# A change to a kernel

A Trainium2 kernel in Tile for eight cores. Each change is traced through the code before it is run; then its result is given, and at the end why.

## The kernel

This version passes the check below.

~~~python
import numpy as np
import ml_dtypes
from contextlib import ExitStack
from concourse import mybir, bass
BF = mybir.dt.bfloat16
F32 = mybir.dt.float32
AF = mybir.ActivationFunctionType
ALU = mybir.AluOpType
AX = mybir.AxisListType
R8 = ("core_a", "core_b", "hbm")
GROUPS = [list(range(8))]
EPS = 1e-5
SC = 1.0 / float(np.sqrt(512.0))
def input_shard_spec():
    return {
        "ctx_1024": (None, R8, None),
        "L0_xattn_Wk_s": (None, R8),
        "L0_xattn_Wq_s": (None, R8),
        "L0_xattn_Wv_s": (R8, None),
        "L0_xattn_Wv_c": (R8, None),
        "L0_xattn_Wg": (R8, None),
        "L0_attn_Wq": (None, R8),
        "L0_attn_Wk": (None, R8),
        "L0_attn_Wv": (None, R8),
        "L0_attn_bq": (R8,),
        "L0_attn_bk": (R8,),
        "L0_attn_bv": (R8,),
        "L0_ffn_shared_gate_w": (None, R8),
        "L0_ffn_shared_up_w": (None, R8),
        "L0_ffn_shared_down_w": (R8, None),
        "L0_ffn_routed_gate_w": (R8, None, None),
        "L0_ffn_routed_up_w": (R8, None, None),
        "L0_ffn_routed_down_w": (R8, None, None),
    }
def _tables():
    p = np.arange(128)
    ident = np.eye(128)
    avg = np.full((128, 128), 1.0 / 512.0)
    neg = np.where(p[None, :] > p[:, None], 1e30, 0.0)
    upper = (p[:, None] < p[None, :]).astype(np.float64)
    ones = np.ones((128, 128))
    sel_o = (p[:, None] % 16 == np.arange(16)[None, :]).astype(np.float64)
    sel_f = np.concatenate(
        [(np.arange(32)[None, :] == 16 * a + p[:, None] % 16) for a in range(2)], 1
    ).astype(np.float64)
    pair = np.zeros((128, 32))
    pair[np.arange(64), np.arange(64) // 2] = 0.5
    irow = np.zeros((128, 32))
    irow[0] = 256.0 * (np.arange(32) - 64)
    tb = np.concatenate([avg, 0 * avg, neg, upper, ones, sel_o, sel_f, pair, irow, np.full((128, 1), 1.0 / 32), np.zeros((128, 1))], 1)
    s = np.arange(128)
    tf = np.zeros((8, 128, 160), np.float32)
    for r in range(8):
        tf[r, :, :128] = ((4 * r + s // 32) * 256 + s % 32 - 64 * 256)[None, :]
        tf[r, :, 128:] = (np.arange(32) - 64)[None, :]
    return ident.astype(ml_dtypes.bfloat16), tb.astype(ml_dtypes.bfloat16), tf
def kernel(tc, ins, outs):
    nc = tc.nc
    ident_np, tb_np, tf_np = _tables()
    ident_d = nc.inline_tensor(ident_np, name="c_ident")
    tb_d = nc.inline_tensor(tb_np, name="c_tb")
    tf_d = nc.inline_tensor(tf_np, name="c_tf")
    X = lambda n: ins["L0_xattn_" + n]
    A = lambda n: ins["L0_attn_" + n]
    Fw = lambda n: ins["L0_ffn_" + n]
    ctx_d = ins["ctx_1024"][0]
    x_d = ins["x"][0]
    es = ExitStack()
    sb = es.enter_context(tc.sbuf_pool(name="sb", bufs=1))
    ps = es.enter_context(tc.psum_pool(name="ps", bufs=1))
    ov = es.enter_context(tc.sbuf_pool(name="ov", bufs=1))
    BASE = {"1": 0, "2": 33280, "3": 33280 + 25600, "4": 33280 + 51200}
    LIM = {"1": 33280, "2": 25600, "3": 25600, "4": 16384}
    used = {}
    def T(shape, dt, name, reg=None):
        if reg is None:
            return sb.tile(shape, dt, name=name)
        size = int(np.prod(shape[1:])) * (4 if dt == F32 else 2)
        off = used.get(reg, 0)
        used[reg] = off + (size + 31) // 32 * 32
        assert used[reg] <= LIM[reg[0]], (reg, used[reg])
        return ov.tile(shape, dt, name=name, offset=BASE[reg[0]] + off)
    def acc(name, shape=(128, 512), dt=F32, tag="acc"):
        return ps.tile(list(shape), dt, name=name, tag=tag, bufs=2)
    def tpt(name, shape=(128, 1024), dt=BF):
        return ps.tile(list(shape), dt, name=name, tag="tp", bufs=2)
    def smt(name, shape, dt=F32):
        return ps.tile(list(shape), dt, name=name, tag="sm", bufs=2)
    chain = []
    def load(out, in_, throttle=0, after=None):
        i = nc.sync.dma_start(out=out, in_=in_)
        if after is not None:
            tc.add_manual_dep(
                i.ins,
                after.ins.name,
                mybir.DependencyInfo(mybir.DependencyClass.Sync, mybir.DependencyReason.DATA),
                reason="order",
            )
        if throttle and len(chain) >= throttle:
            tc.add_manual_dep(
                i.ins,
                chain[-throttle].ins.name,
                mybir.DependencyInfo(mybir.DependencyClass.Sync, mybir.DependencyReason.DATA),
                reason="throttle",
            )
        chain.append(i)
        return i
    def coll(o, i, stream, **kw):
        with tc.collective(replica_groups=GROUPS, shared_outs=[o], sems=1, stream=stream) as cc:
            inc = cc.remote_dma_broadcast_einops(o, i, remote_sem=cc.sems[0], **kw)
            cc.wait_inc(cc.sems[0], inc, acquire=[o])
    mm = nc.tensor.matmul
    V = nc.vector
    S = nc.scalar
    warm = T([128, 512], BF, "warm")
    V.memset(warm[:], 0.0)
    tiny = T([128, 1], F32, "tiny")
    epsc = T([128, 1], F32, "epsc")
    nc.gpsimd.memset(epsc[:], EPS)
    nc.scalar.preload_act_table_set("natural_log_exp_and_others")
    S.activation(out=tiny[:], in_=epsc[:], func=AF.Ln)
    es.enter_context(tc.manual_schedule(engines={mybir.EngineType.PE, mybir.EngineType.SP}))
    wps = smt("wps", (128, 512))
    for j in range(9):
        mm(wps[:], warm[:, 0:128], warm[:], start=True, stop=True)
    ident = T([128, 128], BF, "ident")
    x_sb = T([128, 2, 512], BF, "x_sb")
    wqc = T([128, 4, 512], BF, "wqc", "1")
    wkc = T([128, 4, 512], BF, "wkc", "1")
    ctxT = T([128, 4, 3136], BF, "ctxT", "1")
    ctx = T([128, 25, 512], BF, "ctx", "2")
    Ssb = T([128, 25, 256], F32, "Ssb", "3")
    wks = T([128, 4, 64], BF, "wks")
    wqs = T([128, 4, 65], BF, "wqs")
    rows = T([4, 128], BF, "rows")
    rows2 = T([4, 128], BF, "rows2")
    rows3 = T([4, 128], BF, "rows3")
    brow = T([1, 3, 512], BF, "brow")
    tb = T([128, 786], BF, "tb")
    tf = T([128, 160], F32, "tf")
    x_own = T([32, 512], BF, "x_own")
    ctxr = T([64, 512], BF, "ctxr")
    wv = T([64, 2048], BF, "wv")
    xv = x_d.rearrange("(s a t) h -> a s t h", s=8, a=2)
    def load_ctx(p, after=None, throttle=0):
        load(
            ctx[:, 2 * p:2 * p + 2, :],
            ctx_d[0:3072, :].rearrange("(p a) h -> p a h", p=128)[:, 2 * p:2 * p + 2, :],
            throttle, after,
        )
    load(x_sb[:, 0, :], xv[0])
    load(x_sb[:, 1, :], xv[1])
    load(wks[:], X("Wk_s").rearrange("(k p) c -> p k c", p=128))
    wqv = X("Wq_c").rearrange("(k p) c -> p k c", p=128)
    load(wqc[:, 0:2, :], wqv[:, 0:2, :])
    load(ident[:], ident_d[:, :])
    load(wqc[:, 2:4, :], wqv[:, 2:4, :])
    load(rows[0:4, :], X("bq_c").rearrange("(k p) -> k p", p=128))
    load_ctx(0)
    load_ctx(1)
    load_ctx(2)
    load_ctx(3)
    avg = tb[:, 0:128]
    neg = tb[:, 128:384]
    upper = tb[:, 384:512]
    ones = tb[:, 512:640]
    sel_o = tb[:, 640:656]
    sel_f = tb[:, 656:720].rearrange("p (a c) -> p a c", a=2)
    pair = tb[:, 720:752]
    irow = tb[0:1, 752:784]
    c32 = tb[:, 784:785]
    def rsqrt(t, n):
        S.activation(out=t, in_=t, func=AF.Ln, bias=epsc[0:n])
        return S.activation(out=t, in_=t, func=AF.Exp, scale=-0.5)
    kz = [T([128, 256], BF, "kz%d" % h) for h in range(2)]
    nc.gpsimd.memset(kz[0][64:128, :], 0.0)
    nc.gpsimd.memset(kz[1][0:64, :], 0.0)
    def ln_tok(out, in_, tag):
        st = T([128, 6], F32, "st" + tag)
        mv = T([128, 2], F32, "mv" + tag)
        V.bn_stats(out=st[:], in_=in_)
        V.bn_aggr(out=mv[:], in_=st[:])
        rs = T([128, 1], F32, "rs" + tag)
        S.activation(out=rs[:], in_=mv[:, 1:2], func=AF.Ln, bias=epsc[:])
        S.activation(out=rs[:], in_=rs[:], func=AF.Exp, scale=-0.5)
        V.tensor_scalar(out=out, in0=in_, scalar1=mv[:, 0:1], scalar2=rs[:], op0=ALU.subtract, op1=ALU.mult)
    def fold_mm(pt, wa, wb, os):
        for o in os:
            for h in range(4):
                mm(pt[:, h, :], wa[:, o, 128 * h:128 * h + 128], wb[:, o, :], start=(o == 0 and h == 0), stop=(o == 3 and h == 3))
    xn = T([128, 2, 512], BF, "xn")
    xnT = T([128, 4, 256], BF, "xnT")
    cols = T([128, 16], F32, "cols")
    colb = T([128, 16], BF, "colb")
    H0 = 6
    nm = [T([128, 2], F32, "nm%d" % j) for j in range(2)]
    O = [[acc("O%d" % a, tag="O") for a in range(2)], None]
    Pt = {}
    def perm(ap, k):
        return ap.rearrange("p (c k) -> p k c", k=4)[:, k]
    def rows_of(p):
        return (128, 2) if p < 12 else (64, 1)
    def do_T(p, eng):
        n2 = 2 if p < 12 else 1
        rowsn = 128 if p < 12 else 64
        tp = tpt("tpc%d" % p, (128, 2, 4, 128))
        for tt in range(n2):
            for k in range(4):
                nc.tensor.transpose(
                    tp[:, tt, k, 0:rowsn], perm(ctx[0:rowsn, 2 * p + tt, :], k), ident[0:rowsn, 0:rowsn]
                )
        if p < 12:
            o = ctxT[:, :, 256 * p:256 * p + 256].rearrange("p k (t c) -> p t k c", t=2)
            i = tp[:]
        else:
            o = ctxT[:, :, 3072:3136]
            i = tp[:, 0, :, 0:64]
        if eng == "a":
            S.copy(out=o, in_=i)
        else:
            V.tensor_copy(out=o, in_=i)
    M2 = T([128, 2, 256], F32, "M2")
    Mb = T([128, 256], BF, "Mb")
    mq = [T([128, 2], F32, "mq%d" % j) for j in range(2)]
    dg = T([128, 2, 128], BF, "dg")
    Rb = T([128, 256], F32, "Rb")
    Lh = T([128, 2, 256], BF, "Lh")
    Ll = T([128, 2, 256], BF, "Ll")
    def do_S(p, e=None):
        n, nt = rows_of(p)
        sp = acc("sp%d" % p, (128, 2, 256))
        for tt in range(nt):
            for k in range(4):
                c0 = 128 * (2 * p + tt)
                mm(sp[0:n, tt, :], ctxT[:, k, c0:c0 + n], QT[:, k, :], start=(k == 0), stop=(k == 3))
        S.copy(out=Ssb[0:n, 2 * p:2 * p + nt, :], in_=sp[0:n, 0:nt, :])
        if e is not None:
            E_sub(e)
        if p in (0, H0):
            return
        prev = Ssb[:, 2 * p - 2:2 * p, :] if p in (1, H0 + 1) else M2[0:n, 0:nt, :]
        V.tensor_tensor(out=M2[0:n, 0:nt, :], in0=prev, in1=Ssb[0:n, 2 * p:2 * p + nt, :], op=ALU.max)
        if e is not None:
            E_exp(e)
    def max_merge():
        V.tensor_tensor(out=Mb[:], in0=M2[:, 0, :], in1=M2[:, 1, :], op=ALU.max)
    def max_T(j):
        tm = smt("tm%d" % j, (128, 2, 128), BF)
        for a in range(2):
            nc.tensor.transpose(tm[:, a, :], Mb[:, 128 * a:128 * a + 128], ident[:])
        return tm
    def max_rows(j, tm):
        V.tensor_reduce(out=mq[j][:], in_=tm[:], axis=AX.X, op=ALU.max)
        if j:
            V.tensor_tensor(out=mq[1][:], in0=mq[1][:], in1=mq[0][:], op=ALU.max)
        for a in range(2):
            V.tensor_scalar(out=dg[:, a, :], in0=ident[:], scalar1=mq[j][:, a:a + 1], scalar2=None, op0=ALU.mult)
        V.tensor_scalar(out=nm[j][:], in0=mq[j][:], scalar1=-SC, scalar2=None, op0=ALU.mult)
    def max_bc(j):
        rb = smt("rb%d" % j, (128, 256))
        for a in range(2):
            mm(rb[:, 128 * a:128 * a + 128], ones, dg[:, a, :], start=True, stop=True)
        S.copy(out=Rb[:], in_=rb[:])
    def E_sub(p):
        n, nt = rows_of(p)
        sl = Ssb[0:n, 2 * p:2 * p + nt, :]
        V.tensor_tensor(out=sl, in0=sl, in1=Rb[0:n].unsqueeze(1).to_broadcast([n, nt, 256]), op=ALU.subtract)
    def E_exp(p):
        n, nt = rows_of(p)
        Pt[p] = sb.tile([128, 2, 256], BF, name="P%d" % p, tag="P", bufs=8)
        S.activation(out=Pt[p][0:n, 0:nt, :], in_=Ssb[0:n, 2 * p:2 * p + nt, :], func=AF.Exp, scale=SC)
    def do_E(p):
        E_sub(p)
        E_exp(p)
    Lp = {}
    def do_L(ps_, half, first, last):
        if first:
            Lp[half] = tpt("Lp%d" % half, (128, 256), F32)
        g = 0
        for p in ps_:
            n, nt = rows_of(p)
            for tt in range(nt):
                mm(
                    Lp[half][32 * g:32 * g + 32, :], ones[0:n, 0:32], Pt[p][0:n, tt, :],
                    start=first, stop=last or (half == 1 and p in (10, 11) and g > 0), tile_position=(0, 32 * g),
                )
                g += 1
    def do_V(p, half):
        n, nt = rows_of(p)
        p0, p1 = (0, H0 - 1) if half == 0 else (H0, 12)
        for a in range(2):
            for tt in range(nt):
                mm(
                    O[half][a][:], Pt[p][0:n, tt, 128 * a:128 * a + 128], ctx[0:n, 2 * p + tt, :],
                    start=(p == p0 and tt == 0), stop=(p == p1 and tt == nt - 1),
                )
    vs0 = ExitStack()
    vs0.enter_context(tc.manual_schedule(engines={mybir.EngineType.DVE, mybir.EngineType.Activation}))
    st = [T([128, 6], F32, "stx%d" % a) for a in range(2)]
    mv = [T([128, 2], F32, "mvx%d" % a) for a in range(2)]
    rs = [T([128, 1], F32, "rsx%d" % a) for a in range(2)]
    def ln_stat(a):
        V.bn_stats(out=st[a][:], in_=x_sb[:, a, :])
        V.bn_aggr(out=mv[a][:], in_=st[a][:])
        S.activation(out=rs[a][:], in_=mv[a][:, 1:2], func=AF.Ln, bias=epsc[:])
        S.activation(out=rs[a][:], in_=rs[a][:], func=AF.Exp, scale=-0.5)
    def ln_apply(a):
        V.tensor_scalar(out=xn[:, a, :], in0=x_sb[:, a, :], scalar1=mv[a][:, 0:1], scalar2=rs[a][:], op0=ALU.subtract, op1=ALU.mult)
    def xn_T(a):
        tp = tpt("tpx%d" % a, (128, 4, 128))
        for k in range(4):
            nc.tensor.transpose(tp[:, k, :], xn[:, a, 128 * k:128 * k + 128], ident[:])
        V.tensor_copy(out=xnT[:, :, 128 * a:128 * a + 128], in_=tp[:])
    ln_stat(0)
    ln_stat(1)
    ln_apply(0)
    ln_apply(1)
    faq = smt("faq", (128, 4, 64))
    fold_mm(faq, wqc, wks, (0, 1))
    xn_T(0)
    tpb = smt("tpb", (128, 4), BF)
    nc.tensor.transpose(tpb[:], rows[:, :], ident[0:4, 0:4])
    S.copy(out=colb[:, 0:4], in_=tpb[:])
    fold_mm(faq, wqc, wks, (2, 3))
    fa = T([128, 4, 64], BF, "fwq")
    S.copy(out=fa[:], in_=faq[:])
    xn_T(1)
    pb = smt("pbq", (64, 1))
    for o in range(4):
        mm(pb[:], wks[:, o, :], colb[:, o:o + 1], start=(o == 0), stop=(o == 3))
    bq = T([64, 1], F32, "bq")
    S.copy(out=bq[:], in_=pb[:])
    q_sl = T([64, 256], BF, "q_sl")
    QT = T([128, 4, 256], BF, "QT")
    for a in range(2):
        ha = slice(128 * a, 128 * a + 128)
        pq = acc("pq%d" % a, (64, 128))
        for k in range(4):
            mm(pq[:], fa[:, k, :], xnT[:, k, ha], start=(k == 0), stop=(k == 3))
        qi = V.tensor_scalar(out=q_sl[:, ha], in0=pq[:], scalar1=bq[:], scalar2=None, op0=ALU.add)
        coll(QT[:, :, ha], q_sl[:, ha], "q%d" % a, repeat="R (j k) q -> S (R j) k q", sizes=dict(k=4, j=16))
    do_T(0, "v")
    do_T(1, "a")
    do_T(2, "v")
    def load_brow(j):
        load(brow[:, j, :], X(["bv_s", "bv_c", "bg"][j]).rearrange("(o f) -> o f", o=1))
    def load_row3(j):
        load(rows3[j:j + 1, :], A(["bq", "bk", "bv"][j]).rearrange("(k p) -> k p", p=128))
    load_ctx(4, qi)
    load(rows2[:], X("bq_s").rearrange("(k p) -> k p", p=128))
    load_ctx(5)
    load_brow(0)
    load_ctx(6)
    load(wqs[:, :, 0:64], X("Wq_s").rearrange("(k p) c -> p k c", p=128))
    load_ctx(7)
    load_brow(1)
    load(wkc[:], X("Wk_c").rearrange("(k p) c -> p k c", p=128))
    pid = nc.sync.partition_id()
    load(x_own[:], x_d[bass.ds(pid * 32, 32), :])
    load_ctx(8)
    load(tf[:], tf_d[bass.ds(pid, 1), :, :].rearrange("o p f -> (o p) f"))
    load(wv[:, 1024:2048], X("Wg")[:, :])
    for j, n in enumerate(["Wv_s", "Wv_c"]):
        load(wv[:, 512 * j:512 * j + 512], X(n)[:, :])
    load_ctx(9)
    load_brow(2)
    load(tb[:], tb_d[:, :])
    load_row3(0)
    load_ctx(10)
    load_row3(1)
    load_ctx(11)
    load_row3(2)
    load(ctx[0:64, 24, :], ctx_d[3072:3136, :])
    load(ctxr[:], ctx_d.rearrange("(i n) h -> i n h", n=98)[:, 48:50, :])
    awq = T([128, 4, 128], BF, "awq", "3b")
    awk = T([128, 4, 128], BF, "awk", "3b")
    awv = T([128, 4, 128], BF, "awv", "3b")
    gw = T([128, 4, 32], BF, "gw", "3b")
    wsg = T([128, 4, 128], BF, "wsg", "3b")
    wsu = T([128, 4, 128], BF, "wsu", "3b")
    wsd = T([128, 512], BF, "wsd", "3b")
    awo = T([128, 8, 512], BF, "awo", "3b")
    wg = [T([128, 4, 1024], BF, "wg%d" % e) for e in range(4)]
    wu = [T([128, 4, 1024], BF, "wu%d" % e, [None, "3b", "4b", "4b"][e]) for e in range(4)]
    wd = T([128, 4, 8, 512], BF, "wd", "1b")
    TH = 6
    GATES = [43, 4, 17, 14, 9]
    do_S(0)
    do_T(3, "a")
    do_S(1)
    do_T(4, "v")
    do_S(2)
    do_T(5, "v")
    do_T(6, "a")
    do_S(3)
    do_T(7, "v")
    tpb2 = smt("tpb2", (128, 8), BF)
    nc.tensor.transpose(tpb2[:, 0:4], rows2[:, :], ident[0:4, 0:4])
    V.tensor_copy(out=wqs[:, :, 64], in_=tpb2[:, 0:4])
    do_S(4)
    do_T(8, "v")
    fak = smt("fak", (128, 4, 65))
    fold_mm(fak, wkc, wqs, range(4))
    fb = T([128, 4, 65], BF, "fwk")
    S.copy(out=fb[:], in_=fak[:])
    do_S(5)
    do_T(9, "v")
    max_merge()
    pk = smt("pk", (65, 256))
    for k in range(4):
        mm(pk[:], fb[:, k, :], xnT[:, k, :], start=(k == 0), stop=(k == 3))
    k_sl = T([64, 256], BF, "k_sl")
    beta = T([65, 256], BF, "beta")
    S.copy(out=k_sl[:], in_=pk[0:64])
    S.copy(out=beta[64:65, :], in_=pk[64:65])
    KT2 = T([128, 4, 256], BF, "KT2")
    coll(KT2[:], k_sl[:], "k", repeat="R (j k) q -> S (R j) k q", sizes=dict(k=4, j=16))
    do_S(6)
    do_T(10, "a")
    tm0 = max_T(0)
    max_rows(0, tm0)
    wvT = T([128, 1024], BF, "wvT")
    WT = T([128, 16, 512], BF, "WT", "4")
    tpw = smt("tpw", (128, 16, 64), BF)
    for j in range(16):
        nc.tensor.transpose(tpw[:, j, :], wv[:, 128 * j:128 * j + 128], ident[0:64, 0:64])
    V.tensor_copy(out=wvT[:], in_=tpw[:].rearrange("p j o -> p (j o)"))
    for j in range(4):
        coll(
            WT[:, 4 * j:4 * j + 4, :], wvT[:, 256 * j:256 * j + 256].rearrange("p (j o) -> p j o", j=4),
            "w%d" % j, repeat="R p j o -> S p j (R o)",
        )
    late = []
    def later(out, in_):
        late.append((out, in_))
    def load_w(w, src, es_=range(4)):
        for e in es_:
            for k in range(4):
                for hf in range(2):
                    cs = slice(512 * hf, 512 * hf + 512)
                    later(w[e][:, k, cs], Fw(src)[e, 128 * k:128 * k + 128, cs])
    def issue(n, after=None):
        for j in range(n):
            load(late[0][0], late[0][1], TH, after if j == 0 else None)
            late.pop(0)
    load_w(wg, "routed_gate_w")
    load_w(wu, "routed_up_w", (0,))
    for t_, n in ((awq, "Wq"), (awk, "Wk"), (awv, "Wv")):
        later(t_[:], A(n).rearrange("(k p) c -> p k c", p=128))
    for j in range(4):
        later(awo[:, 2 * j:2 * j + 2, :], A("Wo").rearrange("(k p) c -> p k c", p=128)[:, 2 * j:2 * j + 2, :])
    later(gw[:], Fw("gate_w").rearrange("(k p) c -> p k c", p=128))
    later(wsg[:], Fw("shared_gate_w").rearrange("(k p) c -> p k c", p=128))
    later(wsu[:], Fw("shared_up_w").rearrange("(k p) c -> p k c", p=128))
    later(wsd[:], Fw("shared_down_w")[:, :])
    def load_wd(ks):
        for e in range(4):
            for k in ks:
                later(wd[:, e, k, :], Fw("routed_down_w")[e, 128 * k:128 * k + 128, :])
    load_w(wu, "routed_up_w", (1,))
    load_wd(range(4))
    load_w(wu, "routed_up_w", (2, 3))
    load_wd(range(4, 8))
    issue(GATES[0])
    do_S(7)
    do_T(11, "v")
    max_bc(0)
    do_S(8)
    do_T(12, "a")
    crT = T([128, 4, 64], BF, "crT")
    tpr = smt("tpr", (128, 4, 64), BF)
    for k in range(4):
        nc.tensor.transpose(tpr[:, k, :], perm(ctxr[:, :], k), ident[0:64, 0:64])
    V.tensor_copy(out=crT[:], in_=tpr[:])
    do_S(9, 0)
    do_S(10, 1)
    do_S(11, 2)
    do_S(12)
    max_merge()
    E_sub(3)
    do_V(0, 0)
    do_V(1, 0)
    xoT = T([128, 4, 32], F32, "xoT")
    tpo = smt("tpo", (128, 4, 32), BF)
    for k in range(4):
        nc.tensor.transpose(tpo[:, k, :], x_own[:, 128 * k:128 * k + 128], ident[0:32, 0:32])
    S.copy(out=xoT[:], in_=tpo[:])
    E_exp(3)
    tm1 = max_T(1)
    max_rows(1, tm1)
    E_sub(4)
    E_exp(4)
    E_sub(5)
    do_V(2, 0)
    s2 = smt("s2", (64, 256))
    for k in range(4):
        mm(s2[:], crT[:, k, :], KT2[:, k, :], start=(k == 0), stop=False)
    mm(s2[:], ones[64:65, 0:64], beta[64:65, :], start=False, stop=True)
    max_bc(1)
    E_exp(5)
    dA = T([128, 2], F32, "dA")
    V.tensor_tensor(out=dA[:], in0=nm[1][:], in1=nm[0][:], op=ALU.subtract)
    S.activation(out=dA[:], in_=dA[:], func=AF.Exp)
    do_E(6)
    do_V(3, 0)
    do_E(7)
    do_V(4, 0)
    do_L((0, 1), 0, True, False)
    do_L((2, 3), 0, False, False)
    do_L((4, 5), 0, False, True)
    do_E(8)
    do_V(5, 0)
    do_E(9)
    m2 = T([64, 1], F32, "m2")
    V.tensor_reduce(out=m2[:], in_=s2[:], axis=AX.X, op=ALU.max)
    V.tensor_scalar(out=m2[:], in0=m2[:], scalar1=-SC, scalar2=None, op0=ALU.mult)
    do_E(10)
    p2 = T([64, 256], BF, "p2")
    l2 = T([64, 1], F32, "l2")
    S.activation(out=p2[:], in_=s2[:], func=AF.Exp, bias=m2[:], scale=SC, accum_out=l2[:])
    O[1] = [acc("O1%d" % a) for a in range(2)]
    do_V(6, 1)
    do_E(11)
    do_E(12)
    V.reciprocal(out=l2[:], in_=l2[:])
    V.tensor_scalar(out=p2[:], in0=p2[:], scalar1=l2[:], scalar2=None, op0=ALU.mult)
    do_V(7, 1)
    tpb3 = smt("tpb3", (128, 4), BF)
    nc.tensor.transpose(tpb3[:, 0:3], rows3[0:3, :], ident[0:3, 0:3])
    V.tensor_copy(out=cols[:, 8:11], in_=tpb3[:, 0:3])
    def l_split(j):
        S.copy(out=Lh[:, j, :], in_=Lp[j][:])
        V.tensor_tensor(out=Ll[:, j, :], in0=Lp[j][:], in1=Lh[:, j, :], op=ALU.subtract)
    l_split(0)
    do_L((6, 7), 1, True, False)
    do_L((8, 9), 1, False, False)
    do_L((10, 11), 1, False, False)
    do_L((12,), 1, False, True)
    do_V(8, 1)
    l_split(1)
    OA = T([128, 2, 512], BF, "OA")
    lq = smt("lq", (128, 2, 2))
    for j in range(2):
        for a in range(2):
            for w, src in enumerate((Lh, Ll)):
                mm(lq[:, j, a:a + 1], src[:, j, 128 * a:128 * a + 128], c32, start=(w == 0), stop=(w == 1))
    pbar = smt("pbar", (128, 2, 32))
    for a in range(2):
        mm(pbar[:, a, :], p2[:, 128 * a:128 * a + 128], pair[0:64, :], start=True, stop=True)
    do_V(9, 1)
    ml = T([128, 9, 4], F32, "ml")
    mine = T([128, 4], F32, "mine")
    la = T([128, 2], F32, "la")
    V.tensor_copy(out=mine[:, 0:2], in_=nm[1][:])
    V.tensor_tensor(out=la[:], in0=lq[:, 0, :], in1=dA[:], op=ALU.mult)
    V.tensor_tensor(out=mine[:, 2:4], in0=lq[:, 1, :], in1=la[:], op=ALU.add)
    mi = V.tensor_copy(out=ml[:, 8, :], in_=mine[:])
    coll(ml[:, 0:8, :], mine[:], "m", repeat="R p f -> S p R f")
    issue(GATES[1], mi)
    pbarb = T([128, 2, 32], BF, "pbarb")
    V.tensor_copy(out=pbarb[:], in_=pbar[:])
    V.tensor_scalar(out=OA[:, 0, :], in0=O[0][0][:], scalar1=dA[:, 0:1], scalar2=None, op0=ALU.mult)
    S.activation(out=OA[:, 1, :], in_=O[0][1][:], func=AF.Copy, scale=dA[:, 1:2])
    px = smt("px", (128, 4, 32))
    for k in range(4):
        for a in range(2):
            mm(px[:, k, :], xn[:, a, 128 * k:128 * k + 128], pbarb[:, a, :], start=(a == 0), stop=(a == 1))
    pxb = T([128, 4, 32], BF, "pxb")
    V.tensor_copy(out=pxb[:], in_=px[:])
    for a in range(2):
        mm(O[1][a][:], ident[:], OA[:, a, :], start=False, stop=False)
    do_V(10, 1)
    nM = T([128, 2], F32, "nM")
    V.tensor_reduce(out=nM[:], in_=ml[:, 0:8, 0:2].rearrange("p r f -> p f r"), axis=AX.X, op=ALU.min)
    fr = T([128, 9, 2], F32, "fr")
    V.tensor_tensor(out=fr[:], in0=nM[:].unsqueeze(1).to_broadcast([128, 9, 2]), in1=ml[:, :, 0:2], op=ALU.subtract)
    S.activation(out=fr[:], in_=fr[:], func=AF.Exp)
    lr = T([128, 8, 2], F32, "lr")
    V.tensor_tensor(out=lr[:], in0=fr[:, 0:8, :], in1=ml[:, 0:8, 2:4], op=ALU.mult)
    rl = T([128, 2], F32, "rl")
    V.tensor_reduce(out=rl[:], in_=lr[:].rearrange("p r f -> p f r"), axis=AX.X, op=ALU.add)
    V.reciprocal(out=rl[:], in_=rl[:])
    V.tensor_tensor(out=rl[:], in0=rl[:], in1=fr[:, 8, :], op=ALU.mult)
    do_V(11, 1)
    do_V(12, 1)
    Osend = OA
    S.activation(out=Osend[:, 0, :], in_=O[1][0][:], func=AF.Copy, scale=rl[:, 0:1])
    oi = V.tensor_scalar(out=Osend[:, 1, :], in0=O[1][1][:], scalar1=rl[:, 1:2], scalar2=None, op0=ALU.mult)
    Orecv = T([128, 2, 512], BF, "Orecv")
    for a in range(2):
        coll(Orecv[:, a, :], Osend[:, a, :], "o%d" % a, rearrange="R (S t) f -> S (R t) f", sizes=dict(t=16))
    nc.scalar.preload_act_table_set("exp_and_others")
    issue(GATES[2], oi)
    junk = acc("junk", tag="O")
    def keep_warm(n):
        for _ in range(n):
            mm(junk[:], warm[:, 0:128], warm[:], start=True, stop=True)
    def wmm(out, j, ot, rhs, start, stop):
        mm(out[:, ot, :], WT[:, j, 128 * ot:128 * ot + 128], rhs, start=start, stop=stop)
    def bmm(out, b, ot, start, stop):
        mm(out[:, ot, :], brow[:, b, 128 * ot:128 * ot + 128], one32, start=start, stop=stop)
    one32 = ones[0:1, 0:32]
    sv = smt("sv", (128, 4, 32))
    for ot in range(4):
        for k in range(4):
            wmm(sv, 4 + k, ot, pxb[:, k, :], k == 0 and ot == 0, False)
        bmm(sv, 1, ot, False, ot == 3)
    s2c = T([128, 4, 32], F32, "s2c")
    s2cb = T([128, 4, 32], BF, "s2cb")
    V.tensor_copy(out=s2c[:], in_=sv[:])
    V.tensor_copy(out=s2cb[:], in_=sv[:])
    xbase = T([128, 4, 32], F32, "xbase")
    V.tensor_tensor(out=xbase[:], in0=s2c[:], in1=xoT[:], op=ALU.add)
    vs0.close()
    cp = acc("cp", (128, 4, 32))
    for ot in range(4):
        bmm(cp, 0, ot, ot == 0, False)
    zp = acc("zp", (128, 4, 32))
    for ot in range(4):
        bmm(zp, 2, ot, ot == 0, False)
    def preload(name, after):
        pre = nc.scalar.preload_act_table_set(name)
        tc.add_manual_dep(
            pre.ins, after.ins.name,
            mybir.DependencyInfo(mybir.DependencyClass.NoSync, mybir.DependencyReason.DATA), reason="order",
        )
    op = smt("op", (128, 4, 2, 16))
    for a in range(2):
        for k in range(4):
            mm(op[:, k, a, :], Orecv[:, a, 128 * k:128 * k + 128], sel_o, start=(a == 0 and k == 0), stop=(a == 1 and k == 3))
    for ot in range(4):
        for k in range(4):
            wmm(zp, 12 + k, ot, s2cb[:, k, :], False, False)
    OT = T([128, 4, 32], BF, "OT")
    V.tensor_copy(out=OT[:], in_=op[:].rearrange("p k a t -> p k (a t)"))
    for ot in range(4):
        for k in range(4):
            wmm(cp, k, ot, OT[:, k, :], False, k == 3 and ot == 3)
    c2sb = T([128, 4, 32], BF, "c2sb")
    V.tensor_copy(out=c2sb[:], in_=cp[:])
    dlt = T([128, 4, 32], F32, "dlt")
    V.tensor_tensor(out=dlt[:], in0=cp[:], in1=s2c[:], op=ALU.subtract)
    V.tensor_scalar(out=dlt[:], in0=dlt[:], scalar1=0.5, scalar2=None, op0=ALU.mult)
    for ot in range(4):
        for k in range(4):
            wmm(zp, 8 + k, ot, c2sb[:, k, :], False, k == 3 and ot == 3)
    th = T([128, 4, 32], F32, "th")
    ta = S.activation(out=th[:], in_=zp[:], func=AF.Tanh, scale=0.5)
    preload("natural_log_exp_and_others", ta)
    x1 = T([128, 4, 32], F32, "x1")
    V.scalar_tensor_tensor(out=x1[:], in0=th[:], scalar=1.0, in1=dlt[:], op0=ALU.add, op1=ALU.mult)
    V.tensor_tensor(out=x1[:], in0=x1[:], in1=xbase[:], op=ALU.add)
    last_exp = []
    lis = []
    def ln_T(src, tag):
        xs = T([128, 4, 2, 32], BF, "lx" + tag)
        V.tensor_copy(out=xs[:, :, 0, :], in_=src[:])
        if tag == "2":
            V.tensor_tensor(out=xs[:, :, 1, :], in0=src[:], in1=src[:], op=ALU.mult)
        else:
            S.activation(out=xs[:, :, 1, :], in_=src[:], func=AF.Square)
        lp = smt("lp" + tag, (128, 2, 32))
        keep_warm(3 if tag == "2" else 2)
        for k in range(4):
            mm(lp[:], avg, xs[:, k], start=(k == 0), stop=(k == 3))
        msq = T([128, 32], F32, "lm" + tag)
        S.activation(out=msq[:], in_=lp[:, 0, :], func=AF.Square)
        var = T([128, 32], F32, "lv" + tag)
        V.tensor_tensor(out=var[:], in0=lp[:, 1, :], in1=msq[:], op=ALU.subtract)
        V.tensor_scalar(out=var[:], in0=var[:], scalar1=0.0, scalar2=None, op0=ALU.max)
        xc = T([128, 4, 32], F32, "lc" + tag)
        V.tensor_tensor(out=xc[:], in0=src[:], in1=lp[:, 0, :].unsqueeze(1).to_broadcast([128, 4, 32]), op=ALU.subtract)
        S.activation(out=var[:], in_=var[:], func=AF.Ln, bias=epsc[:])
        last_exp.append(S.activation(out=var[:], in_=var[:], func=AF.Exp, scale=-0.5))
        o = T([128, 4, 32], BF, "lo" + tag)
        g = T([128, 8, 4, 32], BF, "lg" + tag)
        bc2 = var[:].unsqueeze(1).to_broadcast([128, 2, 32])
        for h in range(2):
            ks = slice(2 * h, 2 * h + 2)
            li = V.tensor_tensor(out=o[:, ks, :], in0=xc[:, ks, :], in1=bc2, op=ALU.mult)
        lis.append(li)
        for h in range(2):
            coll(
                g[:].rearrange("p r k t -> p r (k t)")[:, :, 64 * h:64 * h + 64],
                o[:, 2 * h:2 * h + 2, :].rearrange("p k t -> p (k t)"), "n%s%d" % (tag, h), repeat="R p f -> S p R f",
            )
        return g
    X2 = ln_T(x1, "2")
    issue(GATES[3], lis[0])
    keep_warm(9)
    pak = acc("pak", (128, 256))
    for k in range(4):
        mm(pak[:], awk[:, k, :], X2[:, :, k, :], start=(k == 0), stop=(k == 3))
    paq = acc("paq", (128, 256))
    for k in range(4):
        mm(paq[:], awq[:, k, :], X2[:, :, k, :], start=(k == 0), stop=(k == 3))
    S.activation(out=kz[0][0:64, :], in_=pak[0:64], func=AF.Identity, bias=cols[0:64, 9:10])
    S.activation(out=kz[1][64:128, :], in_=pak[64:128], func=AF.Identity, bias=cols[64:128, 9:10])
    qT = T([128, 256], BF, "aq")
    V.tensor_scalar(out=qT[:], in0=paq[:], scalar1=cols[:, 8:9], scalar2=-0.125, op0=ALU.add, op1=ALU.mult)
    vp = smt("vp", (128, 2, 128))
    def tok(out, X, k, rhs, start, stop):
        for r in range(4):
            mm(out[1](r), X[:, 4 * out[0] + r, k, :], rhs, start=start, stop=stop, tile_position=(0, 32 * r))
    for a in range(2):
        for k in range(4):
            tok((a, lambda r: vp[32 * r:32 * r + 32, a, :]), X2, k, awv[:, k, :], k == 0, k == 3)
    vb = T([128, 2, 128], BF, "vb")
    S.copy(out=vb[:], in_=vp[:])
    as1 = [acc("as1%d" % h, (128, 256)) for h in range(2)]
    as0 = acc("as0", (128, 2, 128), tag="O")
    for h in range(2):
        mm(as1[h][:], ident[:], neg, start=True, stop=False)
        mm(as1[h][:], qT[:, 128:256], kz[h][:], start=False, stop=True)
    for h in range(2):
        mm(as0[:, h, :], qT[:, 0:128], kz[h][:, 0:128], start=(h == 0), stop=(h == 1))
    am = T([128, 2, 2], F32, "am")
    al = T([128, 2, 2], F32, "al")
    ap = [T([128, 2, 128 * (a + 1)], BF, "ap%d" % a, "2b") for a in range(2)]
    ass = ((as0[:, 0, :], as0[:, 1, :]), (as1[0][:], as1[1][:]))
    apT = [T([128, 2, a + 1, 128], BF, "apT%d" % a, "2b") for a in range(2)]
    apt = [tpt("apt%d" % a, (128, 2, a + 1, 128)) for a in (1, 0)][::-1]
    keep_warm(6)
    aob = T([128, 256], BF, "aob")
    with tc.manual_schedule(engines={mybir.EngineType.DVE, mybir.EngineType.Activation}):
        def a_exp(a, h):
            S.activation(
                out=ap[a][:, h, :], in_=ass[a][h], func=AF.Exp, bias=am[:, a, h:h + 1], scale=-1.0, accum_out=al[:, a, h:h + 1]
            )
        def a_norm(a, h):
            V.reciprocal(out=al[:, a, h:h + 1], in_=al[:, a, h:h + 1])
            V.tensor_scalar(out=ap[a][:, h, :], in0=ap[a][:, h, :], scalar1=al[:, a, h:h + 1], scalar2=None, op0=ALU.mult)
        def a_T(a, h):
            for b in range(a + 1):
                nc.tensor.transpose(apt[a][:, h, b, :], ap[a][:, h, 128 * b:128 * b + 128], ident[:])
        for h in range(2):
            V.tensor_reduce(out=am[:, 1, h:h + 1], in_=as1[h][:], axis=AX.X, op=ALU.min)
            a_exp(1, h)
        V.tensor_reduce(out=am[:, 0, :], in_=as0[:], axis=AX.X, op=ALU.min)
        for h in range(2):
            a_exp(0, h)
        for a in (1, 0):
            for h in range(2):
                a_norm(a, h)
                a_T(a, h)
        S.copy(out=apT[1][:], in_=apt[1][:])
        V.tensor_copy(out=apT[0][:], in_=apt[0][:])
        ao = [smt("ao%d" % a, (128, 128)) for a in (1, 0)][::-1]
        lo = [slice(64 * h, 64 * h + 64) for h in range(2)]
        for h in range(2):
            for b in range(2):
                mm(ao[1][lo[h], :], vb[:, b, lo[h]], apT[1][:, h, b, :], start=(b == 0), stop=(b == 1))
        for h in range(2):
            mm(ao[0][lo[h], :], vb[:, 0, lo[h]], apT[0][:, h, 0, :], start=True, stop=True)
        S.activation(out=aob[:, 128:256], in_=ao[1][:], func=AF.Identity, bias=cols[:, 10:11])
        ai = V.tensor_scalar(out=aob[:, 0:128], in0=ao[0][:], scalar1=cols[:, 10:11], scalar2=None, op0=ALU.add)
    aor = T([128, 8, 32], BF, "aor")
    coll(aor[:], aob[:], "a", rearrange="R p (S t) -> S p R t")
    issue(GATES[4], ai)
    keep_warm(4)
    yo = smt("yo", (128, 4, 32))
    for ot in range(4):
        for r in range(8):
            mm(yo[:, ot, :], awo[:, r, 128 * ot:128 * ot + 128], aor[:, r, :], start=(r == 0), stop=(r == 7))
    x2 = T([128, 4, 32], F32, "x2")
    V.tensor_tensor(out=x2[:], in0=yo[:], in1=x1[:], op=ALU.add)
    X3 = ln_T(x2, "3")
    issue(len(late), lis[1])
    preload("silu_and_others", last_exp[-1])
    keep_warm(7)
    x2h = T([128, 4, 32], BF, "x2h")
    x2l = T([128, 4, 32], BF, "x2l")
    V.tensor_copy(out=x2h[:], in_=x2[:])
    V.tensor_tensor(out=x2l[:], in0=x2[:], in1=x2h[:], op=ALU.subtract)
    x2p = tpt("x2p", (64, 256), F32)
    for src, first in ((x2h, True), (x2l, False)):
        for hh in range(2):
            for q in range(2):
                mm(x2p[32 * hh:32 * hh + 32, 128 * q:128 * q + 128], src[:, 2 * hh + q, :], ident[:], start=first and q == 0, stop=not first and q == 1, tile_position=(0, 32 * hh))
    keep_warm(4)
    x2n = T([64, 256], F32, "x2n", "2b")
    S.copy(out=x2n[:], in_=x2p[:])
    vs2 = ExitStack()
    vs2.enter_context(tc.manual_schedule(engines={mybir.EngineType.DVE, mybir.EngineType.Activation}))
    lg = smt("lg", (128, 2, 32))
    for k in range(4):
        for a in range(2):
            tok((a, lambda r: lg[32 * r:32 * r + 32, a, :]), X3, k, gw[:, k, :], k == 0 and a == 0, k == 3 and a == 1)
    X3t = T([128, 2, 512], BF, "X3t", "2b")
    tp3 = [acc("tp3%d" % a, (128, 4, 128)) for a in range(2)]
    for a in range(2):
        for k in range(4):
            tok((a, lambda r: tp3[a][32 * r:32 * r + 32, k, :]), X3, k, ident[:], True, True)
    sgu = smt("sgu", (128, 2, 256))
    for k in range(4):
        mm(sgu[:, 0, :], wsg[:, k, :], X3[:, :, k, :], start=(k == 0), stop=(k == 3))
    b32 = lambda t: t[:].unsqueeze(2).to_broadcast([128, 2, 32])
    iot = tf[:, 128:160].unsqueeze(1).to_broadcast([128, 2, 32])
    rmx = T([128, 2], F32, "rmx")
    V.tensor_reduce(out=rmx[:], in_=lg[:], axis=AX.X, op=ALU.max)
    score = T([128, 2], F32, "score")
    S.activation(out=score[:], in_=rmx[:], func=AF.Tanh, scale=0.5)
    e1 = T([128, 2, 32], F32, "e1")
    for a in range(2):
        V.scalar_tensor_tensor(out=e1[:, a, :], in0=lg[:, a, :], scalar=rmx[:, a:a + 1], in1=tf[:, 128:160], op0=ALU.is_equal, op1=ALU.mult)
    V.tensor_scalar(out=score[:], in0=score[:], scalar1=0.5, scalar2=0.5, op0=ALU.mult, op1=ALU.add)
    for a in range(2):
        S.activation(out=X3t[:, a, :], in_=tp3[a][:].rearrange("p k c -> p (k c)"), func=AF.Copy, scale=score[:, a:a + 1])
    rmn = T([128, 2], F32, "rmn")
    V.tensor_reduce(out=rmn[:], in_=e1[:], axis=AX.X, op=ALU.min)
    oh = T([128, 2, 32], BF, "oh")
    V.tensor_tensor(out=oh[:], in0=iot, in1=b32(rmn), op=ALU.is_equal)
    cm = smt("cm", (128, 3, 32))
    mm(cm[:, 0, :], ones[0:1, :], irow, start=True, stop=False)
    mm(cm[:, 1, :], ones[0:1, :], irow, start=False, stop=False)
    mm(cm[:, 0, :], upper, oh[:, 0, :], start=False, stop=False)
    mm(cm[:, 1, :], ones, oh[:, 0, :], start=False, stop=False)
    mm(cm[:, 1, :], upper, oh[:, 1, :], start=False, stop=False)
    for a in range(2):
        mm(cm[:, 2, :], ones, oh[:, a, :], start=False, stop=(a == 1))
    for k in range(4):
        mm(sgu[:, 1, :], wsu[:, k, :], X3[:, :, k, :], start=(k == 0), stop=(k == 3))
    key = T([128, 2], F32, "key")
    for a in range(2):
        V.scalar_tensor_tensor(
            out=e1[:, a, :], in0=oh[:, a, :], scalar=1.0, in1=cm[:, a, :], op0=ALU.mult, op1=ALU.mult, accum_out=key[:, a:a + 1]
        )
    D01 = T([128, 2, 128], BF, "D01", "2b")
    for a in range(2):
        V.tensor_scalar(out=D01[:, a, :], in0=tf[:, 0:128], scalar1=key[:, a:a + 1], scalar2=None, op0=ALU.is_equal)
    cmax = T([128, 1], F32, "cmax")
    cint = T([128, 1], mybir.dt.int32, "cint")
    V.tensor_reduce(out=cmax[:], in_=cm[:, 2, :], axis=AX.X, op=ALU.max)
    ssil = T([128, 256], F32, "ssil")
    S.activation(out=ssil[:], in_=sgu[:, 0, :], func=AF.Silu)
    sact = T([128, 256], BF, "sact")
    nat = lambda t: t.rearrange("p (s a t) -> p s a t", s=8, a=2)
    prm = lambda t: t[:].rearrange("p (a s t) -> p s a t", s=8, a=2)
    V.tensor_tensor(out=prm(sact), in0=nat(ssil[:]), in1=nat(sgu[:, 1, :]), op=ALU.mult)
    XG = T([128, 4, 128], BF, "XG", "2b")
    xgs = [acc("xg", (128, 4, 128), tag="O"), acc("xg2", (128, 4, 128))]
    for a in range(2):
        for k in range(4):
            mm(xgs[k // 2][:, k, :], X3t[:, a, 128 * k:128 * k + 128], D01[:, a, :], start=(a == 0 and k % 2 == 0), stop=(a == 1 and k % 2 == 1))
    V.tensor_copy(out=XG[:, 0], in_=xgs[0][:, 0])
    V.tensor_copy(out=XG[:, 1], in_=xgs[0][:, 1])
    S.copy(out=XG[:, 2:4], in_=xgs[1][:, 2:4])
    dt_p = tpt("dtp", (128, 256))
    for a in range(2):
        nc.tensor.transpose(dt_p[:, 128 * a:128 * a + 128], D01[:, a, :], ident[:])
    DT = T([128, 256], BF, "DT")
    V.tensor_copy(
        out=DT[:].rearrange("p (a s t) -> p s a t", s=8, a=2), in_=dt_p[:].rearrange("p (s a t) -> p s a t", s=8, a=2)
    )
    fps = [[smt("fp0%d" % a, (128, 256)) for a in range(2)]]
    for a in range(2):
        mm(fps[0][a][:], sact[:, 128 * a:128 * a + 128], wsd[:, 0:256], start=True, stop=False)
    V.tensor_scalar(out=cint[:], in0=cmax[:], scalar1=-1.0, scalar2=None, op0=ALU.add)
    V.tensor_scalar(out=cint[:], in0=cint[:], scalar1=5, scalar2=None, op0=ALU.arith_shift_right)
    AT = T([128, 8, 128], BF, "AT", "2b")
    Gt, Ut = {}, {}
    def gu(pt, w, c0, c1):
        n = c1 - c0
        for k in range(4):
            for e in range(4):
                mm(pt[32 * e:32 * e + 32, 0:n], XG[:, k, 32 * e:32 * e + 32], w[e][:, k, c0:c1], start=(k == 0), stop=(k == 3), tile_position=(0, 32 * e))
    act = T([128, 1024], BF, "act", "2b")
    sil = T([128, 1024], BF, "sil", "2b")
    def act_mul(U, c0, c1):
        V.tensor_tensor(out=act[:, c0:c1], in0=sil[:, c0:c1], in1=U[:, 0:c1 - c0], op=ALU.mult)
    def act_T(c0, c1, eng):
        n = (c1 - c0) // 128
        tp = tpt("tpa%d" % c0, (128, n, 128))
        for j in range(n):
            nc.tensor.transpose(tp[:, j, :], act[:, c0 + 128 * j:c0 + 128 * j + 128], ident[:])
        o = AT[:, c0 // 128:c1 // 128, :]
        if eng == "a":
            S.copy(out=o, in_=tp[:])
        else:
            V.tensor_copy(out=o, in_=tp[:])
    G0 = acc("G0")
    gu(G0, wg, 0, 512)
    S.activation(out=sil[:, 0:512], in_=G0[:], func=AF.Silu)
    U0 = acc("U0", tag="O")
    gu(U0, wu, 0, 512)
    act_mul(U0, 0, 512)
    rv = nc.values_load(cint[0:1, 0:1], min_val=0, max_val=7)
    G1 = acc("G1")
    gu(G1, wg, 512, 1024)
    S.activation(out=sil[:, 512:1024], in_=G1[:], func=AF.Silu)
    act_T(0, 512, "v")
    U1a = acc("U1a", tag="O")
    gu(U1a, wu, 512, 768)
    act_mul(U1a, 512, 768)
    U1b = acc("U1b", tag="O")
    gu(U1b, wu, 768, 1024)
    act_mul(U1b, 768, 1024)
    Y = [acc("Y%d" % h, (128, 256)) for h in range(2)]
    def down(h, its):
        for it in its:
            for e in range(4):
                mm(Y[h][32 * e:32 * e + 32, :], AT[:, it, 32 * e:32 * e + 32], wd[:, e, it, 256 * h:256 * h + 256], start=(it == 0), stop=(it == 7), tile_position=(0, 32 * e))
    down(0, range(4))
    act_T(512, 768, "a")
    down(1, range(4))
    act_T(768, 1024, "v")
    down(0, range(4, 6))
    down(1, range(4, 6))
    down(0, range(6, 8))
    down(1, range(6, 8))
    Yb = T([128, 512], BF, "Yb")
    S.copy(out=Yb[:, 0:256], in_=Y[0][:])
    V.tensor_copy(out=Yb[:, 256:512], in_=Y[1][:])
    FS = T([128, 2, 2, 256], BF, "FS", "2b")
    fps.append([acc("fp1%d" % a, (128, 256), tag="O") for a in range(2)])
    for a in range(2):
        mm(fps[1][a][:], sact[:, 128 * a:128 * a + 128], wsd[:, 256:512], start=True, stop=False)
    for h in range(2):
        cs = slice(256 * h, 256 * h + 256)
        for a in range(2):
            mm(fps[h][a][:], DT[:, 128 * a:128 * a + 128], Yb[:, cs], start=False, stop=True)
    for h in range(2):
        S.copy(out=FS[:, h, 0], in_=fps[h][0][:])
        V.tensor_copy(out=FS[:, h, 1], in_=fps[h][1][:])
    pick = lambda t, a: t[:, 128 * a:128 * a + 128]
    with tc.If(rv > 0, preferred_fallthrough_block=False):
        with tc.For_i(0, rv, 1):
            j = 1
            for a in range(2):
                V.tensor_scalar(out=key[:, a:a + 1], in0=key[:, a:a + 1], scalar1=-32.0, scalar2=None, op0=ALU.add)
                V.tensor_scalar(out=D01[:, a, :], in0=tf[:, 0:128], scalar1=key[:, a:a + 1], scalar2=None, op0=ALU.is_equal)
            xp = acc("xg_%d" % j, (128, 4, 128))
            for k in range(4):
                for a in range(2):
                    mm(xp[:, k, :], X3t[:, a, 128 * k:128 * k + 128], D01[:, a, :], start=(a == 0), stop=(a == 1))
            V.tensor_copy(out=XG[:], in_=xp[:])
            dp = tpt("dtp_%d" % j, (128, 256))
            for a in range(2):
                nc.tensor.transpose(pick(dp, a), D01[:, a, :], ident[:])
            V.tensor_copy(
                out=DT[:].rearrange("p (a s t) -> p s a t", s=8, a=2), in_=dp[:].rearrange("p (s a t) -> p s a t", s=8, a=2)
            )
            for i2 in range(2):
                G = acc("G_%d_%d" % (j, i2))
                U = acc("U_%d_%d" % (j, i2), tag="O")
                cs = slice(512 * i2, 512 * i2 + 512)
                gu(G, wg, 512 * i2, 512 * i2 + 512)
                gu(U, wu, 512 * i2, 512 * i2 + 512)
                S.activation(out=sil[:, cs], in_=G[:], func=AF.Silu)
                V.tensor_tensor(out=act[:, cs], in0=sil[:, cs], in1=U[:], op=ALU.mult)
                tp = tpt("tpa_%d_%d" % (j, i2), (128, 4, 128))
                for q in range(4):
                    nc.tensor.transpose(tp[:, q, :], act[:, 512 * i2 + 128 * q:512 * i2 + 128 * q + 128], ident[:])
                V.tensor_copy(out=AT[:, 4 * i2:4 * i2 + 4, :], in_=tp[:])
            Yx = acc("Y_%d" % j, tag="O")
            for it in range(8):
                for e in range(4):
                    mm(Yx[32 * e:32 * e + 32, :], AT[:, it, 32 * e:32 * e + 32], wd[:, e, it, :], start=(it == 0), stop=(it == 7), tile_position=(0, 32 * e))
            V.tensor_copy(out=Yb[:], in_=Yx[:])
            for a in range(2):
                fx = acc("fp_%d_%d" % (j, a))
                mm(fx[:], pick(DT, a), Yb[:], start=True, stop=True)
                fxs = sil[:, 512 * a:512 * a + 512]
                V.tensor_copy(out=fxs, in_=fx[:])
                nc.gpsimd.tensor_tensor(
                    out=FS[:, :, a, :], in0=FS[:, :, a, :], in1=fxs.rearrange("p (h f) -> p h f", h=2), op=ALU.add
                )
    vs2.close()
    fall = T([64, 8, 256], BF, "fall", "2b")
    FR = T([128, 2, 512], BF, "FR", "2b")
    for h in range(2):
        coll(FR[:, h, :], FS[:, h].rearrange("p a h -> p (a h)"), "f%d" % h, rearrange="R (S t) f -> S (R t) f", sizes=dict(t=16))
    finb = T([64, 256], BF, "finb")
    for h in range(2):
        ph = slice(32 * h, 32 * h + 32)
        fin = smt("fin%d" % h, (64, 256))
        for a in range(2):
            mm(fin[ph, :], sel_f[:, a, :], FR[:, h, 256 * a:256 * a + 256], start=(a == 0), stop=(a == 1), tile_position=(0, 32 * h))
        V.tensor_tensor(out=finb[ph], in0=fin[ph, :], in1=x2n[ph], op=ALU.add)
        coll(fall[ph], finb[ph], "z%d" % h, repeat="R p f -> S p R f")
    ov = outs[0][0].rearrange("(r t) (q f) -> q t r f", t=32, q=2)
    for q in range(2):
        nc.sync.dma_start(out=ov[q], in_=fall[32 * q:32 * q + 32])
    es.close()
~~~

## The check

Each version is built for the chip and then run in the instruction-level simulator with its race detector on. The run must end, and the outputs must be finite and agree with the reference within bounds. A version can fail by a data race, a semaphore race, a deadlock, NaN or inf, wrong values, a read of memory that it has not written, or a refusal by the build. The simulator fills memory that was never written with NaN and refuses most reads of bytes that still belong to an earlier tile. Tile gives a tile its slot at its first write; tiles of one tag take their slots in the order in which the code first writes them, while other ready work may be reordered; a deadlock over slots is found when the kernel is built.

## Change 1, to the kernel above

~~~diff
--- before.py
+++ after.py
@@ -172,9 +172,6 @@
     def rsqrt(t, n):
         S.activation(out=t, in_=t, func=AF.Ln, bias=epsc[0:n])
         return S.activation(out=t, in_=t, func=AF.Exp, scale=-0.5)
-    kz = [T([128, 256], BF, "kz%d" % h) for h in range(2)]
-    nc.gpsimd.memset(kz[0][64:128, :], 0.0)
-    nc.gpsimd.memset(kz[1][0:64, :], 0.0)
     def ln_tok(out, in_, tag):
         st = T([128, 6], F32, "st" + tag)
         mv = T([128, 2], F32, "mv" + tag)
@@ -194,16 +191,16 @@
     colb = T([128, 16], BF, "colb")
     H0 = 6
     nm = [T([128, 2], F32, "nm%d" % j) for j in range(2)]
-    O = [[acc("O%d" % a, tag="O") for a in range(2)], None]
+    O = [None, None]
     Pt = {}
     def perm(ap, k):
         return ap.rearrange("p (c k) -> p k c", k=4)[:, k]
     def rows_of(p):
         return (128, 2) if p < 12 else (64, 1)
-    def do_T(p, eng):
+    def do_T(p, eng, early=False):
         n2 = 2 if p < 12 else 1
         rowsn = 128 if p < 12 else 64
-        tp = tpt("tpc%d" % p, (128, 2, 4, 128))
+        tp = acc("tpc%d" % p, (128, 2, 4, 128), dt=BF, tag="O") if early else tpt("tpc%d" % p, (128, 2, 4, 128))
         for tt in range(n2):
             for k in range(4):
                 nc.tensor.transpose(
@@ -341,7 +338,8 @@
         coll(QT[:, :, ha], q_sl[:, ha], "q%d" % a, repeat="R (j k) q -> S (R j) k q", sizes=dict(k=4, j=16))
     do_T(0, "v")
     do_T(1, "a")
-    do_T(2, "v")
+    do_T(2, "v", True)
+    do_T(3, "a", True)
     def load_brow(j):
         load(brow[:, j, :], X(["bv_s", "bv_c", "bg"][j]).rearrange("(o f) -> o f", o=1))
     def load_row3(j):
@@ -386,7 +384,6 @@
     TH = 6
     GATES = [43, 4, 17, 14, 9]
     do_S(0)
-    do_T(3, "a")
     do_S(1)
     do_T(4, "v")
     do_S(2)
@@ -478,6 +475,7 @@
     do_S(12)
     max_merge()
     E_sub(3)
+    O[0] = [acc("O%d" % a, tag="O") for a in range(2)]
     do_V(0, 0)
     do_V(1, 0)
     xoT = T([128, 4, 32], F32, "xoT")
@@ -648,13 +646,17 @@
     ta = S.activation(out=th[:], in_=zp[:], func=AF.Tanh, scale=0.5)
     preload("natural_log_exp_and_others", ta)
     x1 = T([128, 4, 32], F32, "x1")
-    V.scalar_tensor_tensor(out=x1[:], in0=th[:], scalar=1.0, in1=dlt[:], op0=ALU.add, op1=ALU.mult)
-    V.tensor_tensor(out=x1[:], in0=x1[:], in1=xbase[:], op=ALU.add)
+    x1d = T([128, 4, 32], F32, "x1d")
+    V.scalar_tensor_tensor(out=x1d[:], in0=th[:], scalar=1.0, in1=dlt[:], op0=ALU.add, op1=ALU.mult)
+    V.tensor_tensor(out=x1[:], in0=x1d[:], in1=xbase[:], op=ALU.add)
     last_exp = []
     lis = []
     def ln_T(src, tag):
         xs = T([128, 4, 2, 32], BF, "lx" + tag)
-        V.tensor_copy(out=xs[:, :, 0, :], in_=src[:])
+        if tag == "2":
+            V.tensor_tensor(out=xs[:, :, 0, :], in0=x1d[:], in1=xbase[:], op=ALU.add)
+        else:
+            V.tensor_copy(out=xs[:, :, 0, :], in_=src[:])
         if tag == "2":
             V.tensor_tensor(out=xs[:, :, 1, :], in0=src[:], in1=src[:], op=ALU.mult)
         else:
@@ -694,8 +696,8 @@
     paq = acc("paq", (128, 256))
     for k in range(4):
         mm(paq[:], awq[:, k, :], X2[:, :, k, :], start=(k == 0), stop=(k == 3))
-    S.activation(out=kz[0][0:64, :], in_=pak[0:64], func=AF.Identity, bias=cols[0:64, 9:10])
-    S.activation(out=kz[1][64:128, :], in_=pak[64:128], func=AF.Identity, bias=cols[64:128, 9:10])
+    kT = T([128, 256], BF, "kT")
+    S.activation(out=kT[:], in_=pak[:], func=AF.Identity, bias=cols[:, 9:10])
     qT = T([128, 256], BF, "aq")
     V.tensor_scalar(out=qT[:], in0=paq[:], scalar1=cols[:, 8:9], scalar2=-0.125, op0=ALU.add, op1=ALU.mult)
     vp = smt("vp", (128, 2, 128))
@@ -707,13 +709,14 @@
             tok((a, lambda r: vp[32 * r:32 * r + 32, a, :]), X2, k, awv[:, k, :], k == 0, k == 3)
     vb = T([128, 2, 128], BF, "vb")
     S.copy(out=vb[:], in_=vp[:])
+    lo = [slice(64 * h, 64 * h + 64) for h in range(2)]
     as1 = [acc("as1%d" % h, (128, 256)) for h in range(2)]
     as0 = acc("as0", (128, 2, 128), tag="O")
     for h in range(2):
         mm(as1[h][:], ident[:], neg, start=True, stop=False)
-        mm(as1[h][:], qT[:, 128:256], kz[h][:], start=False, stop=True)
+        mm(as1[h][:], qT[lo[h], 128:256], kT[lo[h], :], start=False, stop=True)
     for h in range(2):
-        mm(as0[:, h, :], qT[:, 0:128], kz[h][:, 0:128], start=(h == 0), stop=(h == 1))
+        mm(as0[:, h, :], qT[lo[h], 0:128], kT[lo[h], 0:128], start=(h == 0), stop=(h == 1))
     am = T([128, 2, 2], F32, "am")
     al = T([128, 2, 2], F32, "al")
     ap = [T([128, 2, 128 * (a + 1)], BF, "ap%d" % a, "2b") for a in range(2)]
~~~

### Trace

1. The hunks in order:
 - `kz` and its two gpsimd memsets are removed: 2 × 512 bytes per partition in pool `sb`.
 - `O[0]` starts as `None`; `do_T` gains `early`, which puts `tpc` in PSUM tag "O" (2 slots).
 - `do_T(2, "v", True)` and `do_T(3, "a", True)` use tag "O"; the later `do_T(3, "a")` after `do_S(0)` is removed.
 - `O[0]` is created just before `do_V(0, 0)`.
 - `x1d` (512 bytes) takes the gated product; `x1 = x1d + xbase`; `ln_T("2")` recomputes that sum into `xs[:, :, 0, :]` in bf16.
 - `kT` (512 bytes) replaces `kz`, written by one activation.
 - `lo` is defined earlier, and the score matmuls into `as1[h]` and `as0` contract over `lo[h]`, 64 partitions each.

2. Space. Removed: 1024 bytes. Added: 512 + 512 = 1024. PSUM tags acc, tp, sm and O remain 2 banks each, 8 in all. An early `tpc` is 2·4·128·2 = 2048 bytes, exactly one bank. Nothing grows.

3. Could tag "O" deadlock? First writes in code order: `tpc2` slot 0, `tpc3` slot 1, `O0`, `O1`, then `junk`. `O0` is first written by `do_V(0, 0)` and needs `tpc2`'s copy; `O1` needs `tpc3`'s copy. Those copies are issued on Vector and Scalar before `do_S(0)`, so no copy waits on anything later than itself. `O[0][0]` and `O[0][1]` are then read by the two `OA` instructions before `junk` is written. `O[1]` uses tag "acc". The order of waits runs only forward.

4. Does the earlier `do_T(3)` have its data? It reads `ctx[:, 6:8, :]`, loaded by `load_ctx(3)`, which has no `after`. The first load that waits on `qi` is `load_ctx(4, qi)`. On PE the transposes come after the `pq` matmuls and before `do_S(0)`, which waits for the `QT` exchange; they need neither `QT` nor `qi`. `ctxT` columns 768 to 1023 are written once, by the Scalar copy, and `do_S(3)` reads them later. This closes.

5. Is `O[0]` read before assignment? `do_V(p, half)` evaluates `O[half][a]` at call time. The first half-0 call is `do_V(0, 0)`, right after `O[0] = [acc("O%d" % a, tag="O") for a in range(2)]`. `tpc` is bf16 and `O0` fp32 in one slot, but `start=(p == p0 and tt == 0)` clears the bank's bits, so nothing of the transpose survives in the sum.

6. `x1d`: `scalar_tensor_tensor` writes all [128, 4, 32]; the two adds read it with `xbase`, all SBUF starting at partition 0, the same quadrant. `ln_T` is called for "2" after both. The bf16 output rounds the same fp32 sum that the copy rounded. `x1` is still written for the Square product and for `x2`. This closes.

7. `kT`: `S.activation(out=kT[:], in_=pak[:], ... bias=cols[:, 9:10])` covers 128 partitions, and `cols[:, 8:11]` was written on all 128. Algebraically, zero rows of `kz` contributed nothing, so contracting over `lo[0]` = 0:64 and `lo[1]` = 64:128 gives the same score. Both operands of each matmul start at the same partition, 0 or 64, legal row positions per the Trainium skill's TensorE page. The `lo` later redefined holds the same slices. Values on paper are right.

8. The array position changes, however. With K=128 every score matmul used all row groups. Now h=0 uses rows 0–63 and h=1 rows 64–127, two row tiles. The PE order is:
 - ident/neg into `as1[0]`, all rows; then h=0 into `as1[0]`, rows 0–63;
 - ident/neg into `as1[1]`, all rows; then h=1 into `as1[1]`, rows 64–127;
 - `as0[:, 0, :]`, rows 0–63; then `as0[:, 1, :]`, rows 64–127.

9. Do the `as1` writes meet across row tiles in one bank? `as1[0]` and `as1[1]` are separate "acc" tiles, hence separate banks. Each bank sees one full-height matmul and one half-height matmul; the second shares row groups 0–63 or 64–127 with the first, so it uses rows that the first also occupies. No pair of disjoint row tiles targets one `as1` bank. The last `as1[1]` matmul (rows 64–127) and the first `as0` matmul (rows 0–63) may overlap, but in different banks.

10. Do the `as0` writes? `as0 = acc("as0", (128, 2, 128), tag="O")` is 1024 bytes in one bank; h=0 writes fp32 columns 0–127 and h=1 columns 128–255, both over all 128 output partitions, so all four quadrants. The two matmuls are adjacent, with rows 0–63 and 64–127, disjoint. No instruction stands between them in the loop `mm(as0[:, h, :], qT[lo[h], 0:128], kT[lo[h], 0:128], start=(h == 0), stop=(h == 1))`.

11. Does anything order them? Both come from TensorE, so only queue order applies. The Trainium skill's TensorE page says matmuls in distinct row groups run concurrently, starting about 4 ns apart; completion order does not prevent overlapped writes. Its PSUM page says different row tiles may not access one bank at the same time, that software must synchronize them, and that two such writes into one bank × quadrant raise `PSUM_COLLISION` at four or more fp32 columns. Here it is 128 columns in every quadrant. Tile's serialization covers pairs of two engines; two TensorE writes get no semaphore, and the safe form, one PSUM tile per row tile, holds for `as1` but not for `as0`.

12. Could an existing use of row tiles show the same pair? `s2` ends with K=1 at partition 64 after K=128 matmuls: shared rows. `bmm` is K=1 at partition 0, mixed only with full-height `wmm`. `cm` likewise. `ao`, `x2p` and `fin` are column tiles with K=128. So disjoint row tiles into one bank are new with this change.

13. Weighing: slots, loads, `x1d` and the arithmetic close. The one fault is the pair of adjacent `as0` matmuls from row tiles 0 and 64 into one bank with nothing between them, independent of data. The forecast is a PSUM bank conflict reported by the race detector at the attention scores; the remaining doubt is whether the detector applies the row-tile rule to two instructions of the same queue.

Verdict before the run: it fails with a data race (chance of passing: 17 in 100).

### Result

The version failed with a data race.

~~~text
concourse.bass_interp.WorkerRaceCondition: Worker process crashed during simulation: 1 (exit code 1), 2 (exit code 1), 3 (exit code 1), 4 (exit code 1), 5 (exit code 1), 6 (exit code 1), 7 (exit code 1), 8 (exit code 1)
Worker 1 raised bass_rust.PsumBankConflict: PSUM bank conflict (core 0): PE WRITE(as0_1164) and the earlier PE WRITE(as0_1164) both use PSUM bank 6, partitions 0-31, and nothing orders them: the earlier instruction is PE instruction #1090 and engine PE is only synchronized with PE instructions through #1016. PSUM collision: two Tensor Engine matmuls from different row tiles (stationary operands at SBUF partitions 0 and 64, tiling mode 64x128) write the same PSUM bank quadrant (partitions 0-127 and 0-127) without ordering. The PE array runs different row tiles of one tiling mode concurrently; o [cut]
Prior Instruction I-1169 :  PE Matmult out=[dt.float32@as0_1164_set:[[256, 128], [1, 128]]] in=[dt.bfloat16@kT_1123_set:[[256, 64], [1, 128]], dt.bfloat16@aq_1125_set:[[256, 64], [1, 128]]] start_tensor_calc=True stop_tensor_calc=False tile_size=(64, 128) tile_position=(0, 0) ldweights=False  layer=timed_kernel
Current Instruction I-1170 :  PE Matmult out=[dt.float32@as0_1164_set+128:[[256, 128], [1, 128]]] in=[dt.bfloat16@kT_1123_set+16384:[[256, 64], [1, 128]], dt.bfloat16@aq_1125_set+16384:[[256, 64], [1, 128]]] start_tensor_calc=False stop_tensor_calc=True tile_size=(64, 128) tile_position=(64, 0) ldweights=False  update:S[PE_88]+=2 layer=timed_kernel
Prior Instruction Traceback:
File "kernel.py", line 719, in kernel
mm(as0[:, h, :], qT[lo[h], 0:128], kT[lo[h], 0:128], start=(h == 0), stop=(h == 1))
~~~

## Trying a fix

Steps 10 and 11 found this fault: I-1169 and I-1170 are the two `as0` matmuls, row tiles 0 and 64, in PSUM bank 6. Here each of the two row tiles gets its own bank; with `junk` holding one "O" slot, h=1 fits in tag "sm".

~~~diff
--- before.py
+++ after.py
@@ -712,14 +712,14 @@
     lo = [slice(64 * h, 64 * h + 64) for h in range(2)]
     as1 = [acc("as1%d" % h, (128, 256)) for h in range(2)]
-    as0 = acc("as0", (128, 2, 128), tag="O")
+    as0 = [acc("as00", (128, 128), tag="O"), smt("as01", (128, 128))]
     for h in range(2):
         mm(as1[h][:], ident[:], neg, start=True, stop=False)
         mm(as1[h][:], qT[lo[h], 128:256], kT[lo[h], :], start=False, stop=True)
     for h in range(2):
-        mm(as0[:, h, :], qT[lo[h], 0:128], kT[lo[h], 0:128], start=(h == 0), stop=(h == 1))
+        mm(as0[h][:], qT[lo[h], 0:128], kT[lo[h], 0:128], start=True, stop=True)
     am = T([128, 2, 2], F32, "am")
     al = T([128, 2, 2], F32, "al")
     ap = [T([128, 2, 128 * (a + 1)], BF, "ap%d" % a, "2b") for a in range(2)]
-    ass = ((as0[:, 0, :], as0[:, 1, :]), (as1[0][:], as1[1][:]))
+    ass = ((as0[0][:], as0[1][:]), (as1[0][:], as1[1][:]))
     apT = [T([128, 2, a + 1, 128], BF, "apT%d" % a, "2b") for a in range(2)]
     apt = [tpt("apt%d" % a, (128, 2, a + 1, 128)) for a in (1, 0)][::-1]
@@ -740,6 +740,6 @@
             V.tensor_reduce(out=am[:, 1, h:h + 1], in_=as1[h][:], axis=AX.X, op=ALU.min)
             a_exp(1, h)
-        V.tensor_reduce(out=am[:, 0, :], in_=as0[:], axis=AX.X, op=ALU.min)
         for h in range(2):
+            V.tensor_reduce(out=am[:, 0, h:h + 1], in_=as0[h][:], axis=AX.X, op=ALU.min)
             a_exp(0, h)
         for a in (1, 0):
~~~

The two live tiles never share a bank, so the row tiles cannot meet. In tag "sm", `as01` follows `vp` and can use the slot of `lp2`, read out before the `X2` exchange. `ao1` and `ao0` come later and need `vp` and `as01` released; `vb`'s copy and `a_exp(0, 1)` do that first. The bank total stays 8. The remaining risk is a fault later in the kernel that the crash hid. Chance of passing: 91 in 100.

The patched version passed the check.

The pass confirms that separate tiles remove the conflict, and that slots and values hold; the patched version was not run on a chip. The patch cures the fault and adds no wait between the two matmuls. It gives up the single reduction over both heads: `am[:, 0, :]` now takes two, each followed by its `a_exp(0, h)`, and `as01` takes a slot of tag "sm". No other printed place needs the same mend.

## Why change 1 failed

The rule is the one that the message and the Trainium skill's PSUM page state: different row tiles of one tiling mode may not write the same PSUM bank quadrant at the same time, and queue order does not keep them apart. In the original kernel `kz` held zeros in the other head's rows, so both matmuls contracted over all 128 rows and used no separate row tiles.

The fault is also one of the chip: the skill page records error 1004 for such writes at four or more fp32 columns, and here there are 128. No chip run of this kernel is shown.

The trace in hindsight. The forecast was right, and steps 8, 10 and 11 decided it. Step 9 correctly clears `as1`, whose two heads have separate tiles.

The result settles step 13's doubt whether the detector applies the row-tile rule within one queue. The patched version keeps the tag "O", `x1d` and `kT` edits, so the closings of steps 3 to 7 agree with its pass.

To carry over. When a change cuts a matmul's contraction from 128 rows to partition slices at 0 and 64, check that matmuls from the two row tiles in one tiling mode do not write the same PSUM bank quadrant without a wait or an explicit drain between them, since TensorE queue order does not keep their writes apart.
